# A change to a kernel

A Trainium2 kernel in raw Bass. Each change is traced through the code before it is run; then its result is given, and at the end why.

## The inputs

From the reference program:

~~~python
kernel_name = 'mk_gps_d2_gnn_r16_a80ff8'
~~~

The reference program's inputs, by name, type and shape:

~~~text
x: float32 [6250, 256]
src: int32 [100000]
dst: int32 [100000]
edge_weight: float32 [100000]
L0_gnn_w1: float32 [256, 256]
L0_gnn_gamma1: float32 [256]
L0_gnn_beta1: float32 [256]
L0_gnn_w2: float32 [256, 256]
L0_gnn_eps_weight: float32 [1]
L0_gnn_gamma_h: float32 [256]
L0_gnn_beta_h: float32 [256]
L0_mix_wq: float32 [256, 256]
L0_mix_bq: float32 [256]
L0_mix_wk: float32 [256, 256]
L0_mix_bk: float32 [256]
L0_mix_wv: float32 [256, 256]
L0_mix_bv: float32 [256]
L0_mix_wo: float32 [256, 256]
L0_mix_bo: float32 [256]
L0_ffn_router_w: float32 [32, 256]
L0_ffn_router_b: float32 [32]
L0_ffn_W1: float32 [32, 256, 64]
L0_ffn_b1: float32 [32, 64]
L0_ffn_W2: float32 [32, 64, 256]
L0_ffn_b2: float32 [32, 256]
L1_gnn_W1: float32 [256, 256]
L1_gnn_b1: float32 [256]
L1_gnn_W2: float32 [256, 256]
L1_gnn_b2: float32 [256]
L1_mix_W_qk: float32 [2, 256, 256]
L1_mix_b_qk: float32 [2, 256]
L1_mix_W_v: float32 [256, 256]
L1_mix_b_v: float32 [256]
L1_mix_gamma: float32 [256]
L1_mix_beta: float32 [256]
L1_ffn_W_fx: float32 [256, 512]
L1_ffn_b_fx: float32 [512]
L1_ffn_W_x: float32 [256, 512]
L1_ffn_b_x: float32 [512]
L1_ffn_W_slice: float32 [64, 64]
L1_ffn_b_slice: float32 [64]
L1_ffn_W_q: float32 [64, 64]
L1_ffn_W_k: float32 [64, 64]
L1_ffn_W_v: float32 [64, 64]
L1_ffn_W_out: float32 [512, 256]
L1_ffn_b_out: float32 [256]
L1_ffn_temperature: float32 [1, 8, 1, 1]
~~~

## The kernel

This version passes the check below. Parts that the changes do not touch are left out, as marked.

~~~python
from contextlib import ExitStack
import concourse.bass as bass
from concourse import mybir
F32 = mybir.dt.float32
I32 = mybir.dt.int32
BF16 = mybir.dt.bfloat16
ALU = mybir.AluOpType
ACT = mybir.ActivationFunctionType
AX = mybir.AxisListType
N, E, D = 6250, 100000, 256
P = 128
C = D // P
BODY = 2 * P
FULL = N // BODY
LAST = N - FULL * BODY
NTILE = 2 * FULL + 1
# ... lines 17 to 33 left out
def wait(eng, sem, value, gate=None):
    if isinstance(value, int):
        if value > 0:
            eng.wait_ge(sem, value)
        return
    eng.wait_ge(sem, value)
    if gate is not None:
        eng.sem_inc(gate, 1)
# ... lines 42 to 45 left out
def rows(ap, i, tiles, width=None):
    if len(tiles) == 2:
        return ap[bass.ds(i * BODY, BODY), :].rearrange("(j p) d -> p j d", p=P)
    return ap[FULL * BODY:N, :].rearrange("(j p) d -> p j d", j=1)
# ... lines 50 to 71 left out
    def sem(self, name):
        if name in POOL_DMA:
            return self.pool_dma(name)
        s = self.ctx.enter_context(self.nc.semaphore(name + self.tag))
        self.sems.append(s)
        return s
    def pool_dma(self, name):
        return self.kit.ctx.enter_context(self.nc.semaphore(name + self.tag))
    def sb(self, name, shape, dt=F32):
        return self.ctx.enter_context(self.nc.sbuf_tensor(name + self.tag, shape, dt))
# ... lines 82 to 87 left out
def halves(ap):
    return ap.rearrange("p (c n) -> p c n", c=C)
# ... lines 90 to 93 left out
        self.first, self.last = n == 0, n == FULL
        self.tiles = (LAST,) if self.last else (P, P)
# ... lines 96 to 98 left out
        for step, lag in steps:
            if 0 <= p - lag <= FULL:
                step(Unit(p - lag))
def free(eng, sem, u, step=1, gate=None):
    wait(eng, sem, (u.n - (SLOTS - 1)) * step, gate)
class Slots:
    def __init__(self, st, name, shape, dt=F32, dma=None):
# ... lines 106 to 123 left out
class PipedNorm:
    def __init__(self, st, tag, src, width=D, dma="pool", xn=None):
# ... lines 126 to 130 left out
        self.xn = xn if xn is not None else Slots(st, f"pxn{tag}", [P, 2, width], dma=dma)
# ... lines 132 to 134 left out
    def moments(self, dve, u):
# ... lines 136 to 157 left out
def stage_setup(nc, kit, a, d):
    k = kit
    with Stage(nc, kit) as st:
# ... lines 161 to 171 left out
        step = st.sem("step")
# ... lines 173 to 324 left out
def stage_front(nc, kit, a, d):
    k = kit
    with Stage(nc, kit) as st:
        x = Slots(st, "x", [P, 2, D], dma="sp")
        nm = PipedNorm(st, "a", x, D)
        turned, own_done, gsp, gpool = (st.sem(n) for n in "turned own_done gsp gpool".split())
        with nc.Block() as block:
# ... lines 332 to 345 left out
            def _(dve):
                def moments(u):
# ... lines 348 to 361 left out
            def _(pe):
                def turn(u):
                    wait(pe, nm.xn_done, u.n + 1)
                    free(pe, own_done, u)
                    pe_turn(k, pe, k.bank[u.j], nm.xn[u], u.tiles, turned)
# ... lines 367 to 373 left out
def chunks(ap):
    return ap[:, 0:C * P].rearrange("p (c n) -> p c n", c=C)
class LinearAttention:
    XN = 3
    UNITS = FULL + 1
    MIX = 20
    longest, follows = 1, False
    def __init__(self, st, a, d):
        k = self.k = st.kit
        self.a, self.d = a, d
        self.xn = [st.sb(f"side_xn{j}", [P, 2, D + 1]) for j in range(self.XN)]
        self.x = [st.sb(f"side_x{j}", [P, 2, D]) for j in range(self.XN)]
        self.xnT = st.sb("side_xnT", [P, C, BODY])
# ... lines 387 to 389 left out
        self.e, self.nr, self.s = (st.sb("side_" + n, [P, C, BODY]) for n in ("e", "nr", "s"))
# ... lines 391 to 393 left out
        self.loaded = [st.sem(f"side_loaded{j}") for j in range(self.XN)]
        (self.one, self.turned, self.xnT_done, self.key_psum, self.z_done, self.ez_done, self.kf_done, self.summed,
         self.a_read, self.a_turned, self.at_done, self.kv_psum, self.masked, self.m0_psum, self.m0_done) = (
            st.sem("side_" + n) for n in "one turned xnT_done key_psum z_done ez_done kf_done summed a_read a_turned at_done kv_psum masked m0_psum m0_done".split())
        (self.q_psum, self.e_done, self.q_done, self.nrm_psum, self.nr_done, self.qn_done, self.mix_psum,
         self.s_done, self.back, self.half, self.xm_done, self.sent) = (
            st.sem("side_" + n) for n in "q_psum e_done q_done nrm_psum nr_done qn_done mix_psum s_done back half xm_done sent".split())
        M, key, once = self.MIX, self.key, self.once
# ... lines 402 to 417 left out
    def once(self, at, step):
        return lambda i, w: step() if i == at else None
    def engine(self, sp=None, act=None, dve=None, pe=None):
        self.e_sp, self.e_act, self.e_dve, self.e_pe = sp, act, dve, pe
        if dve is not None:
            for t in self.xn:
                dve.memset(t[:, :, D:D + 1], 1.0).then_inc(self.one, 1)
    def tiles(self, u):
        return (P, P) if u < FULL else (LAST,)
    def buffer(self, v):
        return (self.UNITS + v) % self.XN
    def has_loaded(self, eng, v):
        eng.wait_ge(self.loaded[self.buffer(v)], 32 * (v // self.XN + 1))
# ... lines 431 to 435 left out
    def move_keys(self, n):
        sp, j, tiles = self.e_sp, n % self.XN, self.tiles(n)
        wait(sp, self.summed, n - self.XN + 1)
        sp.dma_start(self.xn[j][0:tiles[0], 0:len(tiles), 0:D], rows(self.d.xn, n, tiles)).then_inc(self.keys_loaded[j], 16)
    def move_mix(self, v):
        sp, j, tiles = self.e_sp, self.buffer(v), self.tiles(v)
        w, n = tiles[0], len(tiles)
        if v < self.XN:
            wait(sp, self.summed, self.UNITS + v - self.XN + 1)
        wait(sp, self.xm_done, v - self.XN + 1)
        sp.dma_start(self.xn[j][0:w, 0:n, 0:D], rows(self.d.xn, v, tiles)).then_inc(self.loaded[j], 16)
        sp.dma_start(self.x[j][0:w, 0:n, :], rows(self.a["x"], v, tiles)).then_inc(self.loaded[j], 16)
        if v >= self.XN - 1:
            self.send(v - self.XN + 1)
    def send(self, v):
        sp, tiles = self.e_sp, self.tiles(v)
        sp.wait_ge(self.xm_done, v + 1)
        sp.dma_start(rows(self.d.xm, v, tiles), self.xm[0:tiles[0], 0:len(tiles), :]).then_inc(self.sent, 16)
# ... lines 454 to 459 left out
    def turn_unit(self, n, xn, tiles):
        pe, k = self.e_pe, self.k
        wait(pe, self.xnT_done, n)
        pe_turn(k, pe, k.bank[2], xn, tiles, self.turned)
    def copy_unit(self, n, size):
        act = self.e_act
        wait(act, self.turned, n + 1)
        act.activation(self.xnT[:, :, 0:size], halves(self.k.bank[2][:])[:, :, 0:size], ACT.Copy).then_inc(self.xnT_done, 1)
    def turn_key(self, u, tiles):
        self.e_pe.wait_ge(self.keys_loaded[u % self.XN], 16 * (u // self.XN + 1))
        self.turn_unit(u, self.xn[u % self.XN], tiles)
    def copy_key(self, u, tiles):
        wait(self.e_act, self.key_psum, u)
        self.copy_unit(u, sum(tiles))
    def keys(self, u, tiles):
        pe, k = self.e_pe, self.k
        wait(pe, self.xnT_done, u + 1)
        wait(pe, self.z_done, u)
        for j, w in enumerate(tiles):
            for c in range(C):
                ins = pe.matmul(k.bank[5][0:w, j * D:(j + 1) * D], self.xnT[:, c, j * P:j * P + w], k.wkv0[:, c, 0:D], start=(c == 0), stop=(c == C - 1))
        ins.then_inc(self.key_psum, 1)
    def key_bias(self, u, tiles):
        dve, k, w, n = self.e_dve, self.k, tiles[0], len(tiles)
        wait(dve, self.key_psum, u + 1)
        wait(dve, self.kf_done, u - 1)
        dve.tensor_tensor(self.z[u % 2][0:w, 0:n, :], k.bank[5][0:w, 0:n * D].rearrange("p (j d) -> p j d", d=D),
                          k.bkv0[0:w, 0:D].rearrange("p (a d) -> p a d", a=1).to_broadcast([w, n, D]), ALU.add).then_inc(self.z_done, 1)
    def exp_key(self, u, tiles):
        act, w, n = self.e_act, tiles[0], len(tiles)
        z = self.z[u % 2][0:w, 0:n, :]
        wait(act, self.z_done, u + 1)
# ... lines 492 to 494 left out
    def key_features(self, u, tiles):
        dve, w, n, j = self.e_dve, tiles[0], len(tiles), u % 2
        wait(dve, self.ez_done, u + 1)
        wait(dve, self.summed, u - 1)
        dve.scalar_tensor_tensor(out=self.kf[j][0:w, 0:n, :], in0=self.ez[j][0:w, 0:n, :], scalar=1.0, in1=self.z[j][0:w, 0:n, :], op0=ALU.min, op1=ALU.add).then_inc(self.kf_done, 1)
    def sums(self, u, tiles):
        pe, k = self.e_pe, self.k
        if u == 0:
            pe.wait_ge(self.one, self.XN)
# ... lines 504 to 508 left out
        ins.then_inc(self.summed, 1)
    def read_A(self):
        dve, k = self.e_dve, self.k
        dve.wait_ge(self.summed, self.UNITS)
# ... lines 513 to 518 left out
    def turn_A(self):
        pe, k = self.e_pe, self.k
        pe.wait_ge(self.a_read, 1)
        pe.wait_ge(self.xnT_done, self.UNITS)
        pe.wait_ge(self.z_done, self.UNITS)
# ... lines 524 to 528 left out
    def copy_AT(self):
        dve, k = self.e_dve, self.k
        dve.wait_ge(self.a_turned, 1)
        for bank, o in ((2, 0), (5, 1)):
# ... lines 533 to 561 left out
    def turn(self, v, _):
        if v < self.UNITS:
            self.has_loaded(self.e_pe, v)
            self.turn_unit(self.UNITS + v, self.xn[self.buffer(v)], self.tiles(v))
    def copy_xnT(self, v, _):
        if v < self.UNITS:
            self.e_act.wait_ge(self.key_psum, self.UNITS)
            wait(self.e_act, self.q_psum, v)
            self.copy_unit(self.UNITS + v, sum(self.tiles(v)))
    def query(self, v, _):
# ... lines 572 to 574 left out
        wait(pe, self.xnT_done, self.UNITS + v + 1)
        wait(pe, self.e_done, v)
# ... lines 577 to 580 left out
    def exp(self, v, _):
# ... lines 582 to 591 left out
        ins.then_inc(self.e_done, 1)
    def features(self, v, _):
# ... lines 594 to 596 left out
        wait(dve, self.e_done, v + 1)
# ... lines 598 to 608 left out
    def normalise(self, v, _):
        if v >= self.UNITS:
            return
        dve, k, q, n = self.e_dve, self.k, self.q[v % 2], sum(self.tiles(v))
        nr = self.nr[:, :, 0:n]
        wait(dve, self.nrm_psum, v + 1)
        dve.tensor_scalar(nr, halves(k.bank[4][:])[:, :, 0:n], 1e-6, None, ALU.add).then_inc(self.nr_done, 1)
# ... lines 616 to 619 left out
    def mix(self, v, _):
        if v >= self.UNITS:
            return
        pe, k, n = self.e_pe, self.k, sum(self.tiles(v))
# ... lines 624 to 626 left out
        for o in range(C):
            for c in range(C):
                ins = pe.matmul(k.bank[5][:, o * BODY:o * BODY + n], k.m0[:, c, o * P:(o + 1) * P], self.q[v % 2][:, c, 0:n], start=(c == 0), stop=(c == C - 1))
        ins.then_inc(self.mix_psum, 1)
    def add_bias(self, v, _):
        if v >= self.UNITS:
            return
        act, k, n = self.e_act, self.k, sum(self.tiles(v))
        wait(act, self.mix_psum, v + 1)
        wait(act, self.back, v)
        for c in range(C):
            ins = act.activation(self.s[:, c, 0:n], k.bank[5][:, c * BODY:c * BODY + n], ACT.Identity, bias=k.boc[:, c:c + 1])
        ins.then_inc(self.s_done, 1)
    def turn_back(self, v, _):
        if v >= self.UNITS:
            return
        pe, k = self.e_pe, self.k
        wait(pe, self.s_done, v + 1)
        wait(pe, self.half, v)
        for j, w in enumerate(self.tiles(v)):
            for c in range(C):
                ins = pe.transpose(k.bank[6][0:w, j * D + c * P:j * D + (c + 1) * P], self.s[:, c, j * P:j * P + w], k.ident[:])
        ins.then_inc(self.back, 1)
    def sum(self, v, _):
        if v >= self.UNITS:
            return
        dve, k, j, tiles = self.e_dve, self.k, self.buffer(v), self.tiles(v)
        w, n = tiles[0], len(tiles)
        xm = self.xm[0:w, 0:n, :]
        wait(dve, self.back, v + 1)
        self.has_loaded(dve, v)
        wait(dve, self.sent, 16 * v)
        dve.tensor_tensor(xm, k.bank[6][0:w, 0:n * D].rearrange("p (j d) -> p j d", d=D), self.x[j][0:w, 0:n, :], ALU.add).then_inc(self.half, 1)
        wait(dve, self.half, v + 1)
        dve.tensor_tensor(xm, xm, self.xn[j][0:w, 0:n, 0:D], ALU.add).then_inc(self.xm_done, 1)
class Between:
    XN, T, SENT = 3, 3, 5
    KEYS = FULL + 1
    FIRST = KEYS // 2 + 2
    longest, follows = 4, True
    def __init__(self, st, a, d):
        k = self.k = st.kit
        self.d = d
# ... lines 670 to 702 stand in the diff
    def engine(self, sp=None, act=None, dve=None, pe=None):
        self.e_sp, self.e_act, self.e_dve, self.e_pe = sp, act, dve, pe
        if dve is not None:
            for t in self.xn:
                dve.memset(t[:, :, D:D + 1], 1.0).then_inc(self.one, 1)
    def tiles(self, u):
        return (P, P) if u < FULL else (LAST,)
    def load(self, n):
        sp, j, u, before = self.e_sp, n % self.XN, n % self.KEYS, n - self.XN
        tiles = self.tiles(u)
        if before >= self.KEYS:
            wait(sp, self.summed, before - self.KEYS + 1)
        else:
            wait(sp, self.turned, before + 1)
        sp.dma_start(self.xn[j][0:tiles[0], 0:len(tiles), 0:D], rows(self.d.xn, u, tiles)).then_inc(self.loaded[j], 16)
    def move(self, i, w):
# ... lines 719 to 728 stand in the diff
        sp.dma_start(tile_rows(self.d.t2, i, w), self.t[i % self.T][0:w, :]).then_inc(self.stored[i % self.T], 16)
    def sp_end(self, sp):
        for i in range(NTILE - self.SENT, NTILE):
            self.send(i)
        for j in range(self.T):
            sp.wait_ge(self.stored[j], 16 * ((NTILE - 1 - j) // self.T + 1))
    def turn_unit(self, n, u):
        pe, k = self.e_pe, self.k
        pe.wait_ge(self.loaded[n % self.XN], 16 * (n // self.XN + 1))
        wait(pe, self.xnT_done, n)
        pe_turn(k, pe, k.bank[2], self.xn[n % self.XN], self.tiles(u), self.turned)
    def copy_unit(self, n, u):
        act, size = self.e_act, sum(self.tiles(u))
        wait(act, self.turned, n + 1)
        act.activation(self.xnT[:, :, 0:size], halves(self.k.bank[2][:])[:, :, 0:size], ACT.Copy).then_inc(self.xnT_done, 1)
    def max_turn(self, h):
        return lambda i, w: self.turn_unit(2 * i + h, 2 * i + h) if 2 * i + h < self.KEYS else None
    def max_copy(self, h):
        def step(i, w):
            u = 2 * i + h
            if u < self.KEYS:
                wait(self.e_act, self.key_psum, u)
                self.copy_unit(u, u)
        return step
    def max_keys(self, h):
        def step(i, w):
            u = 2 * i + h
            if u >= self.KEYS:
# ... lines 757 to 784 stand in the diff
    def spread(self):
        pe, k = self.e_pe, self.k
        pe.wait_ge(self.mb_done, 1)
        for c in range(C):
            ins = pe.matmul(k.bank[4][:, c * P:(c + 1) * P], self.mb[:, c, :], k.ident[:], start=True, stop=True)
        ins.then_inc(self.mb_psum, 1)
    def shift(self):
# ... lines 792 to 831 stand in the diff
        if u >= self.KEYS:
            return
        pe, k = self.e_pe, self.k
        if u == 0:
# ... lines 836 to 845 stand in the diff
        at = slice(i * P, i * P + w)
        wait(dve, self.t_psum, i - 1)
        dve.tensor_tensor(self.h[i % 2][:, :, 0:w], k.accT[:, :, at], over_halves(k.dinv[:, at], w), ALU.mult).then_inc(self.scaled, 1)
    def relu(self, i, w):
        act, k, h = self.e_act, self.k, self.h[i % 2]
        wait(act, self.scaled, i + 1)
        for c in range(C):
            ins = act.activation(h[:, c, 0:w], h[:, c, 0:w], ACT.Relu, bias=k.bg1c[:, c:c + 1])
        ins.then_inc(self.h_done, 1)
    def product(self, i, w):
        pe, k = self.e_pe, self.k
        wait(pe, self.h_done, i + 1)
        wait(pe, self.own_done, i)
        for c in range(C):
            ins = pe.matmul(k.bank[6][0:w, 0:D], self.h[i % 2][:, c, 0:w], k.wg2[:, c, :], start=(c == 0), stop=(c == C - 1))
        ins.then_inc(self.t_psum, 1)
    def scale_t(self, i, w):
        act, k = self.e_act, self.k
        wait(act, self.t_psum, i + 1)
        wait(act, self.stored[i % self.T], 16 * (i // self.T))
        wait(act, self.t_turned, i - self.T + 1)
        act.activation(self.t[i % self.T][0:w, :], k.bank[6][0:w, 0:D], ACT.Copy, scale=k.wdeg[0:w, i:i + 1]).then_inc(self.t_done, 1)
    def turn_t(self, i, w):
        pe, k = self.e_pe, self.k
        wait(pe, self.t_done, i + 1)
        for c in range(C):
            ins = pe.transpose(k.bank[6][:, c * P:c * P + w], self.t[i % self.T][0:w, c * P:(c + 1) * P], k.ident[0:w, 0:w])
        ins.then_inc(self.t_turned, 1)
    def own(self, i, w):
        dve, k = self.e_dve, self.k
        wait(dve, self.t_turned, i + 1)
        dve.tensor_copy(k.accT[:, :, i * P:i * P + w], chunks(k.bank[6])[:, :, 0:w]).then_inc(self.own_done, 1)
    def vec(self, ins):
        self.n_vec += 1
        ins.then_inc(self.lam_vec, 1)
        self.e_dve.wait_ge(self.lam_vec, self.n_vec)
    def divide(self):
        dve, k = self.e_dve, self.k
        self.n_vec = 0
        dve.wait_ge(self.summed, self.KEYS)
        for c in range(C):
            self.vec(dve.reciprocal(self.rsum[:, c:c + 1], k.bank[4 + c][:, D:D + 1]))
            self.vec(dve.tensor_scalar(self.A[:, c, :], k.bank[4 + c][:, 0:D], self.rsum[:, c:c + 1], None, ALU.mult))
# ... lines 889 to 895 stand in the diff
        ins.then_inc(self.a_turned, 1)
    def copy_AT(self):
        dve, k = self.e_dve, self.k
        dve.wait_ge(self.a_turned, 1)
        for o in range(C):
            ins = dve.tensor_copy(self.AT[:, o, :], k.bank[2 + o][:, 0:D])
        self.vec(ins)
    def values(self):
        pe, k = self.e_pe, self.k
        pe.wait_ge(self.lam_vec, 5)
        for c in range(C):
            for o in range(C):
                ins = pe.matmul(k.bank[4 + c][:, 0:D], self.AT[:, o, c * P:(c + 1) * P], k.wkv1[:, o, D:2 * D], start=(o == 0), stop=(o == C - 1))
        ins.then_inc(self.lam_psum, 1)
    def moments(self):
        dve, k = self.e_dve, self.k
# ... lines 912 to 916 left out
    def deviation(self):
        act, k = self.e_act, self.k
        act.wait_ge(self.lam_vec, 11)
        act.activation(self.dev[:], self.mean_var[:, :, 1], ACT.Sqrt, bias=k.eps[:]).then_inc(self.dev_done, 1)
    def normalise(self):
        dve, k = self.e_dve, self.k
# ... lines 923 to 930 left out
    def queries(self):
        pe, k = self.e_pe, self.k
# ... lines 933 to 939 left out
    def copy_mq(self):
        dve, k = self.e_dve, self.k
# ... lines 942 to 945 left out
class Slices:
    XN, LG, SENT = 4, 4, 7
    longest, follows = 5, True
    def __init__(self, st, a, d):
        k = self.k = st.kit
        self.d = d
        self.xn = [st.sb(f"side_xn{j}", [P, D]) for j in range(self.XN)]
        self.loaded = [st.sem(f"side_loaded{j}") for j in range(self.XN)]
        self.xnT = k.ks[:]
# ... lines 955 to 961 left out
        self.mx = [st.sb(f"side_mx{j}", [P, HEADS]) for j in range(2)]
        self.tot = st.sb("side_tot", [P, HEADS])
        (self.scaled, self.h_done, self.turned2, self.xnT_done, self.mixed, self.x3_half, self.x3_done, self.stat_done, self.mv_done, self.sd_done, self.rs_done,
         self.xn3_done, self.turned3, self.xnT3_done, self.lg_psum, self.lg_done, self.mx_done, self.sub_done, self.e_done,
         self.tot_done, self.sw_done, self.summed, self.sw_turned, self.swT_done) = (
            st.sem("side_" + n) for n in ("scaled h_done turned2 xnT_done mixed x3_half x3_done stat_done mv_done sd_done rs_done "
# ... lines 968 to 972 left out
    def engine(self, sp=None, act=None, dve=None, pe=None):
        self.e_sp, self.e_act, self.e_dve, self.e_pe = sp, act, dve, pe
    def has_loaded(self, eng, i):
        eng.wait_ge(self.loaded[i % self.XN], 16 * (i // self.XN + 1))
# ... lines 977 to 982 left out
    def move(self, i, w):
        sp, d, j = self.e_sp, self.d, i % self.XN
        wait(sp, self.x3_done, i - self.XN + 1)
        sp.dma_start(self.xn[j][0:w, :], tile_rows(d.xn, i, w)).then_inc(self.loaded[j], 16)
# ... lines 987 to 989 left out
        sp, w = self.e_sp, width(i)
# ... lines 991 to 997 left out
    def scale(self, i, w):
# ... lines 999 to 1001 left out
        dve.tensor_tensor(self.h[i % 2][:, :, 0:w], k.accT[:, :, at], over_halves(k.dinv[:, at], w), ALU.mult).then_inc(self.scaled, 1)
    def relu(self, i, w):
        act, k, h = self.e_act, self.k, self.h[i % 2]
        wait(act, self.scaled, i + 1)
        for c in range(C):
            ins = act.activation(h[:, c, 0:w], h[:, c, 0:w], ACT.Relu, bias=k.bg2c[:, c:c + 1])
        ins.then_inc(self.h_done, 1)
# ... lines 1009 to 1016 left out
    def copy_xnT2(self, i, w):
# ... lines 1018 to 1020 left out
        act.activation(self.xnT[:, :, 0:w], chunks(self.k.bank[2])[:, :, 0:w], ACT.Copy).then_inc(self.xnT_done, 1)
    def mix(self, i, w):
        pe, k = self.e_pe, self.k
        wait(pe, self.xnT_done, i + 1)
        wait(pe, self.h_done, i + 1)
# ... lines 1026 to 1030 left out
    def combine(self, i, w):
# ... lines 1032 to 1034 left out
        dve.scalar_tensor_tensor(out=x3, in0=chunks(self.xn[j])[0:w, :, :], scalar=k.dev2[0:w, i:i + 1], in1=chunks(k.bank[2])[0:w, :, :], op0=ALU.mult, op1=ALU.add).then_inc(self.x3_half, 1)
        wait(dve, self.x3_half, i + 1)
        dve.scalar_tensor_tensor(out=x3, in0=x3, scalar=k.mean2[0:w, i:i + 1], in1=chunks(k.bmq)[0:w, :, :], op0=ALU.add, op1=ALU.add).then_inc(self.x3_done, 1)
# ... lines 1038 to 1049 left out
    def normalise(self, i, w):
# ... lines 1051 to 1055 left out
        wait(dve, self.summed, i - self.LG + 1)
# ... lines 1057 to 1063 left out
    def copy_xnT3(self, i, w):
# ... lines 1065 to 1067 left out
        act.activation(self.xnT3[i % 2][:, :, 0:w], chunks(self.k.bank[2])[:, :, 0:w], ACT.Copy).then_inc(self.xnT3_done, 1)
# ... lines 1069 to 1076 left out
    def below_max(self, i, w):
        dve, k, lg, mx = self.e_dve, self.k, self.lg[i % self.LG], self.mx[i % 2]
        wait(dve, self.lg_psum, i + 1)
        wait(dve, self.summed, i - self.LG + 1)
# ... lines 1081 to 1083 left out
        dve.tensor_reduce(mx[0:w, :], self.heads(lg, w), AX.X, ALU.max).then_inc(self.mx_done, 1)
        wait(dve, self.mx_done, i + 1)
        dve.tensor_tensor(self.heads(lg, w), self.heads(lg, w), self.over(mx, w), ALU.subtract).then_inc(self.sub_done, 1)
    def exp(self, i, w):
        act, lg = self.e_act, self.lg[i % self.LG]
        wait(act, self.sub_done, i + 1)
        act.activation(lg[0:w, :], lg[0:w, :], ACT.Exp).then_inc(self.e_done, 1)
    def weights(self, i, w):
        dve, lg = self.e_dve, self.lg[i % self.LG]
        wait(dve, self.e_done, i + 1)
        wait(dve, self.sw_done, i)
        dve.tensor_reduce(self.tot[0:w, :], self.heads(lg, w), AX.X, ALU.add).then_inc(self.tot_done, 1)
# ... lines 1096 to 1099 left out
    def sums(self, i, w):
        pe, k, lg = self.e_pe, self.k, self.lg[i % self.LG]
        wait(pe, self.sw_done, i + 1)
        last = i == NTILE - 1
# ... lines 1104 to 1107 left out
        ins.then_inc(self.summed, 1)
# ... lines 1109 to 1115 left out
    def copy_swT(self, i, w):
# ... lines 1117 to 1119 left out
        act.activation(self.swT[i % 2][:, :, 0:w], self.k.bank[6][:].rearrange("p (q n) -> p q n", n=P)[:, :, 0:w], ACT.Copy).then_inc(self.swT_done, 1)
# ... lines 1121 to 1400 left out
def stage_gnn_first(nc, kit, a, d):
    k = kit
    with Stage(nc, kit) as st:
# ... lines 1404 to 1411 left out
        z_done, kept, stat_done = (st.sem(s) for s in ("z_done", "kept", "stat_done"))
# ... lines 1413 to 1418 left out
        with nc.Block() as block:
            @block.sync
            def _(sp):
                def first(dst, src):
# ... lines 1423 to 1547 left out
def stage_gnn_second(nc, kit, a, d):
    k = kit
    with Stage(nc, kit) as st:
# ... lines 1551 to 1553 left out
        h_done, u_done, kept, stat_done, spread = (st.sem(s) for s in ("h_done", "u_done", "kept", "stat_done", "spread"))
# ... lines 1555 to 1625 left out
def stage_route(nc, kit, a, d):
    k = kit
    LASTT = NTILE - 1
    with Stage(nc, kit) as st:
        flat = lambda t: t.rearrange("p a b -> p (a b)")
        wide = [P, NTILE, EXPERTS]
        one = st.sb("one", wide, BF16)
# ... lines 1633 to 1636 left out
        with Stage(nc, kit) as sr:
# ... lines 1638 to 1640 left out
            xnT = Slots(sr, "xnT", [P, C, BODY])
            lgall = sr.sb("lgall", wide)
            eq = sr.sb("eq", wide)
            mx = sr.sb("mx", [P, NTILE])
            first = sr.sb("first", [P, NTILE])
# ... lines 1646 to 1658 left out
            r_done, back, x1_done, turned, xnT_done, lg_psum, lg_done, ranked, one_done, placed, counted, slot_done, numbered, tab_done, tab_turned, widened = (
# ... lines 1660 to 1670 left out
            with nc.Block() as block:
# ... lines 1672 to 1698 left out
                def _(act):
                    def relu(u):
# ... lines 1701 to 1704 left out
                    def copy_xnT(u):
                        wait(act, turned, u.n + 1)
                        free(act, lg_psum, u)
                        act.activation(xnT[u][:, :, 0:u.wt], halves(k.bank[u.n % 2][:])[:, :, 0:u.wt], ACT.Copy).then_inc(xnT_done, 1)
# ... lines 1709 to 1788 left out
                def _(pe):
# ... lines 1790 to 1796 left out
                    def turn(u):
                        wait(pe, nm.xn_done, u.n + 1)
                        wait(pe, xnT_done, u.n - 1)
                        pe_turn(k, pe, k.bank[u.n % 2], nm.xn[u], u.tiles, turned)
# ... lines 1801 to 1830 left out
def stage_experts(nc, kit, a, d, one, rank, tstart, tails):
# ... lines 1832 to 1834 left out
    with Stage(nc, kit) as st:
# ... lines 1836 to 1848 left out
        padded, turned, xT_done, hid, h_done, out_psum, y_done = (st.sem(n) for n in "padded turned xT_done hid h_done out_psum y_done".split())
        pages = d.xs.rearrange("(n p) d -> n p d", p=P)
        def tiles(eng, *steps):
            for p in range(SORTED + max(lag for _, lag in steps)):
                for step, lag in steps:
                    if 0 <= p - lag < SORTED:
                        step(p - lag)
        with nc.Block() as block:
# ... lines 1857 to 1878 left out
            def _(pe):
                pe.wait_ge(padded, 2 * DEEP + 2)
                def turn(t):
                    r, j = t % DEEP, t % 2
                    wait(pe, x_loaded[r], 16 * (t // DEEP + 1))
                    wait(pe, xT_done, t - 1)
                    for c in range(C):
                        ins = pe.transpose(k.bank[j][:, c * P:(c + 1) * P], xt[r][:, c::C], k.ident[:])
                    ins.then_inc(turned, 1)
# ... lines 1888 to 1943 left out
def stage_second_front(nc, kit, a, d):
    k = kit
    with Stage(nc, kit) as st:
# ... lines 1947 to 1949 left out
        xnT = Slots(st, "xnT", [P, C, BODY])
# ... lines 1951 to 1953 left out
        x2_done, turned, xnT_done, t_psum, t_done, t_turned, own_done, gsp, gpool, gact = (
            st.sem(n) for n in "x2_done turned xnT_done t_psum t_done t_turned own_done gsp gpool gact".split())
        with nc.Block() as block:
            @block.sync
            def _(sp):
# ... lines 1959 to 1964 left out
                def store_t(u):
                    wait(sp, t_done, u.n + 1, gsp)
# ... lines 1967 to 1998 left out
            def _(act):
                def copy_xnT(u):
                    wait(act, turned, u.n + 1)
                    free(act, t_psum, u)
                    act.activation(xnT[u][:, :, 0:u.wt], halves(k.bank[0][:])[:, :, 0:u.wt], ACT.Copy).then_inc(xnT_done, 1)
                def own(u):
                    wait(act, t_turned, u.n + 1)
                    act.activation(k.accT[:, :, bass.ds(u.n * BODY, u.wt)], halves(k.bank[3][:])[:, :, 0:u.wt], ACT.Copy).then_inc(own_done, 1)
                def scale(u):
                    t.sent(act, u)
                    free(act, t_turned, u)
                    wait(act, t_psum, u.n + 1, gact)
                    for j, w in enumerate(u.tiles):
                        ins = act.activation(t[u][0:w, j, :], k.bank[1][0:w, j * D:(j + 1) * D], ACT.Copy, scale=k.wdeg[0:w, bass.ds(u.n * 2 + j, 1)])
                    ins.then_inc(t_done, 1)
                pipeline(act, (copy_xnT, 3), (own, 5), (scale, 4))
            @block.tensor
            def _(pe):
                def turn(u):
                    wait(pe, nm.xn_done, u.n + 1)
                    wait(pe, xnT_done, u.n)
                    pe_turn(k, pe, k.bank[0], nm.xn[u], u.tiles, turned)
                def products(u):
                    wait(pe, xnT_done, u.n + 1)
                    wait(pe, t_done, u.n)
# ... lines 2024 to 2026 left out
                    ins.then_inc(t_psum, 1)
                def turn_t(u):
                    wait(pe, t_done, u.n + 1)
                    wait(pe, own_done, u.n)
                    pe_turn(k, pe, k.bank[3], t[u], u.tiles, t_turned)
                pipeline(pe, (turn, 3), (turn_t, 5), (products, 4))
def stage_heads(nc, kit, a, d):
# ... lines 2034 to 2036 left out
    with Stage(nc, kit) as st:
        Tt = st.sb("Tt", [P, NC4, D + 1])
        T = st.sb("T", [P, C, HS])
# ... lines 2040 to 2042 left out
        t_read, t_turned, t_out = st.sem("t_read"), st.sem("t_turned"), st.sem("t_out")
        with nc.Block() as block:
            @block.vector
            def _(dve):
# ... lines 2047 to 2055 left out
                dve.wait_ge(t_turned, 1)
# ... lines 2057 to 2060 left out
            def _(pe):
# ... lines 2062 to 2066 left out
                ins.then_inc(t_turned, 1)
# ... lines 2068 to 2072 left out
        (raw_psum, tok_done, qkv_psum, qk_done, v_done, att_psum, max_done, sub_done, exp_done, tot_done,
         att_turned, atT_done, o_psum, oT_done, m_psum, m_done, moved) = (
            st.sem(n) for n in ("raw_psum tok_done qkv_psum qk_done v_done att_psum max_done sub_done exp_done tot_done "
# ... lines 2076 to 2081 left out
        with nc.Block() as block:
# ... lines 2083 to 2114 left out
            def _(dve):
# ... lines 2116 to 2120 left out
                dve.tensor_reduce(peak[:], by_head(b[5]), AX.X, ALU.max).then_inc(max_done, 1)
                dve.wait_ge(max_done, 1)
                dve.tensor_tensor(at[:], by_head(b[5]), each(peak), ALU.subtract).then_inc(sub_done, 1)
                dve.wait_ge(exp_done, 1)
                dve.tensor_reduce(tot[:], at[:], AX.X, ALU.add).then_inc(tot_done, 1)
# ... lines 2126 to 2140 left out
            def _(act):
                act.wait_ge(qkv_psum, 2)
                act.activation(kT[:], by_head(b[3]), ACT.Copy).then_inc(qk_done, 1)
                act.wait_ge(qkv_psum, 3)
                act.activation(vv[:], by_head(b[4]), ACT.Copy).then_inc(v_done, 1)
# ... lines 2146 to 2152 left out
def stage_out(nc, kit, a, d, out):
# ... lines 2154 to 2156 left out
    with Stage(nc, kit) as st:
        swT = Slots(st, "swT", [P, 2, HS], dma="sp")
        y = Slots(st, "y", [P, 2, D], dma="pool")
        y_psum, a_done, y_done, gpool = (st.sem(n) for n in "y_psum a_done y_done gpool".split())
        with nc.Block() as block:
            @block.sync
            def _(sp):
                def load(u):
                    free(sp, y_psum, u)
                    at = u.n * BODY
                    if u.last:
                        cut = lambda t: t.rearrange("p (q n) -> p q n", n=P)[:, :, 0:LAST]
                        sp.dma_start(cut(swT[u][:, 0, :]), cut(d.swT[at:at + P, :])).then_inc(swT.sem[u.j], 16)
                    else:
                        sp.dma_start(swT[u][:], d.swT[at:at + BODY, :].rearrange("(j p) n -> p j n", p=P)).then_inc(swT.sem[u.j], 16)
# ... lines 2172 to 2180 left out
            def _(dve):
                def add(u):
# ... lines 2183 to 2188 left out
                    for j, w in enumerate(u.tiles):
                        t = 2 * u.n + j
                        ins = dve.tensor_tensor(chunks(y[u][:, j, :])[0:w, :, :], chunks(y[u][:, j, :])[0:w, :, :], k.accT[0:w, :, t * P:(t + 1) * P], ALU.add)
# ... lines 2192 to 2194 left out
            def _(pe):
                def product(u):
                    swT.landed(pe, u)
                    wait(pe, a_done, u.n - 3)
                    for j, w in enumerate(u.tiles):
# ... lines 2200 to 2202 left out
                pipeline(pe, (product, 0))
def build(nc, a, out):
    HS = HEADS * SLICES
    with ExitStack() as ctx:
        k, d = Kit(), Kit()
        k.ctx, k.stages = ctx, 0
        def sb(name, shape, dt=F32):
            return ctx.enter_context(nc.sbuf_tensor(name, shape, dt))
        def dram(name, shape, dt=F32):
            return nc.dram_tensor("d_" + name, shape, dt).ap()
        k.bank = [ctx.enter_context(nc.psum_tensor(f"bank{b}", [P, 512], F32)) for b in range(8)]
        d.xn = dram("xn", [N, D])
        d.xm = dram("xm", [N, D])
        d.xs = dram("xs", [EXPERTS * REGION * P, D])
# ... lines 2217 to 2222 stand in the diff
        d.deg = dram("deg", [2, NTILE * P])
        d.acc = dram("acc", [NTILE * P, AW], F32)
        k.ident = sb("ident", [P, P])
        k.tri = sb("tri", [P, P])
        k.hmask = sb("hmask", [P, P])
        k.ones = sb("ones", [P, P])
        k.iota_i = sb("iota_i", [P, P], I32)
        k.iota = sb("iota", [P, P])
        k.eps = sb("eps", [P, 1])
        k.mhalf = sb("mhalf", [P, 2])
        k.wq0 = sb("wq0", [P, C, D])
        k.w1T = sb("w1T", [P, C, D])
        k.w2T = sb("w2T", [P, C, D])
# ... lines 2236 to 2267 left out
        with ExitStack() as early:
# ... lines 2269 to 2273 left out
            stage_aggregate(nc, k, a, d, d.xn, LinearAttention, count=True)
# ... lines 2275 to 2277 left out
        k.wkv1 = sb("wkv1", [P, C, 2 * D])
# ... lines 2279 to 2331 left out
~~~

## The check

Each version is built for the chip and then run in the instruction-level simulator with its race detector on. The run must end, and the outputs must be finite and agree with the reference within bounds. A version can fail by a data race, a semaphore race, a deadlock, NaN or inf, wrong values, a read of memory that it has not written, or a refusal by the build. The simulator fills memory that was never written with NaN and refuses most reads of bytes that still belong to an earlier tile. The race detector takes semaphore waits and drains, with what follows from them, as order. Queue order serves between TensorE's matmuls and transposes, except in the row-tile case below; on another engine it does not order a compute instruction's write after an earlier compute instruction's read, whatever the distance. It also counts as data races, when nothing orders them, two engines on one PSUM bank and 32-partition quadrant, reads included; two matmuls from different row tiles of one tiling mode into one bank and quadrant; and two Pool instructions in which different Q7 cores both read or both write the same 16 partitions, the cores being counted from each operand's start partition. A wait on an engine's compute instruction covers its earlier compute instructions. Most reads of SBUF or PSUM bytes last written under another tensor's name are refused, padding included.

## Change 1, to the kernel above

~~~diff
--- before.py
+++ after.py
@@ -670,33 +670,34 @@
         self.xn = [st.sb(f"side_xn{j}", [P, 2, D + 1]) for j in range(self.XN)]
         self.loaded = [st.sem(f"side_loaded{j}") for j in range(self.XN)]
         self.xnT = st.sb("side_xnT", [P, C, BODY])
-        self.z = st.sb("side_z", [P, 2, D])
+        self.z = [st.sb(f"side_z{j}", [P, 2, D]) for j in range(2)]
+        self.key_moved = [st.sem(f"side_key_moved{j}") for j in range(2)]
         self.h = [chunks(k.wq0[:, c, :]) for c in range(C)]
         self.t = [st.sb(f"side_t{j}", [P, D]) for j in range(self.T)]
         self.stored = [st.sem(f"side_stored{j}") for j in range(self.T)]
         self.A, self.AT, self.qb, self.lam = k.m0, k.wg1, k.ks, st.sb("lam", [P, C, D])
         self.mean_var, self.lam_stat = st.sb("lam_mv", [P, C, 2]), st.sb("lam_stat", [P, C, 6])
         self.rsum, self.dev, self.scl, self.shf = (st.sb("lam_" + n, [P, C]) for n in "rsum dev scl shf".split())
-        (self.one, self.turned, self.xnT_done, self.k_psum, self.z_done, self.e_done, self.summed,
+        (self.one, self.turned, self.xnT_done, self.z_done, self.e_done, self.summed,
          self.scaled, self.h_done, self.t_psum, self.t_done, self.t_turned, self.own_done) = (
-            st.sem("side_" + n) for n in "one turned xnT_done k_psum z_done e_done summed scaled h_done t_psum t_done t_turned own_done".split())
-        self.kmax = st.sb("kmax", [P, C, self.KEYS])
+            st.sem("side_" + n) for n in "one turned xnT_done z_done e_done summed scaled h_done t_psum t_done t_turned own_done".split())
+        self.kmax = st.sb("kmax", [P, 2, D])
         self.mx, self.mb = st.sb("mx", [P, C]), st.sb("mb", [P, C, P])
-        self.key_psum, self.max_done, self.mx_done, self.mb_done, self.mb_psum, self.shift_done = (
-            st.sem("side_" + n) for n in "key_psum max_done mx_done mb_done mb_psum shift_done".split())
+        self.key_psum, self.max_done, self.key_kept, self.max_turned, self.mx_done, self.mb_done, self.mb_psum, self.shift_done = (
+            st.sem("side_" + n) for n in "key_psum max_done key_kept max_turned mx_done mb_done mb_psum shift_done".split())
         self.lam_vec, self.a_turned, self.lam_psum, self.dev_done, self.mq_psum = (
             st.sem(n) for n in "lam_vec a_turned lam_psum dev_done mq_psum".split())
         first = self.FIRST
         end = first + self.KEYS + 1
-        self.pe = {0: [(self.max_turn(0), 0), (self.turn, first)],
+        self.pe = {0: [(self.max_turn(0), 0)],
                    2: [(self.turn_t, 3), (self.once(end + 2, self.turn_A), 0), (self.once(end + 4, self.values), 0), (self.once(end + 7, self.queries), 0)],
-                   4: [(self.max_keys(0), 0), (self.keys, first)], 6: [(self.sum, first + 1)], 8: [(self.max_turn(1), 0)],
-                   10: [(self.product, 2), (self.once(first - 1, self.spread), 0)], 12: [(self.max_keys(1), 0)]}
-        self.act = {0: [(self.scale_t, 3)], 2: [(self.max_copy(0), 0), (self.copy_xnT, first)], 3: [(self.once(end + 5, self.deviation), 0)], 6: [(self.relu, 2)],
-                    10: [(self.max_copy(1), 0)], 13: [(self.exp, first)]}
-        self.dve = {(0, "a"): [(self.greatest(1), 1), (self.once(first - 1, self.greatest_of_all), 0), (self.once(first, self.shift), 0)],
+                   4: [(self.max_keys(0), 0), (self.once(first - 1, self.turn_max), 0)], 6: [(self.sum, first + 1)], 8: [(self.max_turn(1), 0)],
+                   10: [(self.product, 2)], 12: [(self.max_keys(1), 0)], 15: [(self.once(first - 1, self.spread), 0)]}
+        self.act = {0: [(self.scale_t, 3)], 2: [(self.max_copy(0), 0)], 3: [(self.once(end + 5, self.deviation), 0)], 4: [(self.keep(1), 1)], 6: [(self.relu, 2)],
+                    10: [(self.max_copy(1), 0)], 11: [(self.keep(0), 0)], 13: [(self.exp, first)]}
+        self.dve = {(0, "a"): [(self.greatest(1), 1), (self.once(first - 1, self.greater_half), 0), (self.once(first, self.shift), 0)],
                     (0, "b"): [(self.scale, 2), (self.own, 3)],
-                    (1, "a"): [(self.greatest(0), 0), (self.add_bias, first), (self.once(end + 1, self.divide), 0), (self.once(end + 3, self.copy_AT), 0), (self.once(end + 4, self.moments), 0),
+                    (1, "a"): [(self.greatest(0), 0), (self.once(first - 1, self.greatest_of_all), 0), (self.add_bias, first), (self.once(end + 1, self.divide), 0), (self.once(end + 3, self.copy_AT), 0), (self.once(end + 4, self.moments), 0),
                                (self.once(end + 6, self.normalise), 0), (self.once(end + 8, self.copy_mq), 0)]}
     def once(self, at, step):
         return lambda i, w: step() if i == at else None
@@ -719,10 +720,25 @@
         for n in (2 * i, 2 * i + 1):
             if n < self.KEYS:
                 self.load(n)
+        for n in (2 * i - 2, 2 * i - 1):
+            if 0 <= n < self.KEYS:
+                self.store_keys(n)
         if 0 <= i - self.FIRST + 1 < self.KEYS:
             self.load(self.KEYS + i - self.FIRST + 1)
+            self.load_keys(i - self.FIRST + 1)
         if i >= self.SENT:
             self.send(i - self.SENT)
+    def store_keys(self, u):
+        sp, tiles = self.e_sp, self.tiles(u)
+        wait(sp, self.key_kept, u + 1)
+        sp.dma_start(rows(self.d.keys, u, tiles), self.z[u % 2][0:tiles[0], 0:len(tiles), :]).then_inc(self.key_moved[u % 2], 16)
+    def load_keys(self, u):
+        sp, tiles = self.e_sp, self.tiles(u)
+        if u < 2:
+            for j in range(2):
+                sp.wait_ge(self.key_moved[j], 16 * ((self.KEYS + 1 - j) // 2))
+        wait(sp, self.summed, u - 1)
+        sp.dma_start(self.z[u % 2][0:tiles[0], 0:len(tiles), :], rows(self.d.keys, u, tiles)).then_inc(self.key_moved[u % 2], 16)
     def send(self, i):
         sp, w = self.e_sp, width(i)
         sp.wait_ge(self.t_done, i + 1)
@@ -757,28 +773,55 @@
                 return
             pe, k, n = self.e_pe, self.k, sum(self.tiles(u))
             wait(pe, self.xnT_done, u + 1)
-            wait(pe, self.max_done, u)
-            for o in range(C):
+            wait(pe, self.key_kept, u)
+            for j, w in enumerate(self.tiles(u)):
                 for c in range(C):
-                    ins = pe.matmul(k.bank[3][:, o * BODY:o * BODY + n], k.wkv1[:, c, o * P:(o + 1) * P], self.xnT[:, c, 0:n], start=(c == 0), stop=(c == C - 1))
+                    ins = pe.matmul(k.bank[3][0:w, j * D:(j + 1) * D], self.xnT[:, c, j * P:j * P + w], k.wkv1[:, c, 0:D], start=(c == 0), stop=(c == C - 1))
             ins.then_inc(self.key_psum, 1)
+        return step
+    def keep(self, h):
+        def step(i, w):
+            u = 2 * i + h
+            if u < self.KEYS:
+                act, k, tiles = self.e_act, self.k, self.tiles(u)
+                wait(act, self.key_psum, u + 1)
+                wait(act, self.key_moved[u % 2], 16 * (u // 2))
+                wait(act, self.max_done, u - 1)
+                n = len(tiles)
+                act.activation(self.z[u % 2][0:tiles[0], 0:n, :], k.bank[3][0:tiles[0], 0:n * D].rearrange("p (j d) -> p j d", d=D), ACT.Copy).then_inc(self.key_kept, 1)
         return step
     def greatest(self, h):
         def step(i, w):
             u = 2 * i + h
             if u >= self.KEYS:
                 return
-            dve, n = self.e_dve, sum(self.tiles(u))
-            wait(dve, self.key_psum, u + 1)
-            dve.tensor_reduce(self.kmax[:, :, u:u + 1], halves(self.k.bank[3][:])[:, :, 0:n], AX.X, ALU.max).then_inc(self.max_done, 1)
+            dve, tiles = self.e_dve, self.tiles(u)
+            w, n = tiles[0], len(tiles)
+            keys, most = self.z[u % 2][0:w, 0:n, :], self.kmax[0:w, 0:n, :]
+            wait(dve, self.key_kept, u + 1)
+            wait(dve, self.max_done, u)
+            if u == 0:
+                dve.tensor_copy(most, keys).then_inc(self.max_done, 1)
+            else:
+                dve.tensor_tensor(most, keys, most, ALU.max).then_inc(self.max_done, 1)
         return step
+    def greater_half(self):
+        dve = self.e_dve
+        dve.wait_ge(self.max_done, self.KEYS)
+        dve.tensor_tensor(self.kmax[:, 0, :], self.kmax[:, 0, :], self.kmax[:, 1, :], ALU.max).then_inc(self.mx_done, 1)
+    def turn_max(self):
+        pe, k = self.e_pe, self.k
+        pe.wait_ge(self.mx_done, 1)
+        for c in range(C):
+            ins = pe.transpose(k.bank[4][:, c * P:(c + 1) * P], self.kmax[:, 0, c * P:(c + 1) * P], k.ident[:])
+        ins.then_inc(self.max_turned, 1)
     def greatest_of_all(self):
         dve, k = self.e_dve, self.k
-        dve.wait_ge(self.max_done, self.KEYS)
-        dve.tensor_reduce(self.mx[:], self.kmax[:], AX.X, ALU.max).then_inc(self.mx_done, 1)
-        dve.wait_ge(self.mx_done, 1)
+        dve.wait_ge(self.max_turned, 1)
+        dve.tensor_reduce(self.mx[:], chunks(k.bank[4]), AX.X, ALU.max).then_inc(self.mx_done, 1)
+        dve.wait_ge(self.mx_done, 2)
         dve.tensor_tensor(self.mx[:], self.mx[:], k.bk1c[:], ALU.add).then_inc(self.mx_done, 1)
-        dve.wait_ge(self.mx_done, 2)
+        dve.wait_ge(self.mx_done, 3)
         for c in range(C):
             ins = dve.tensor_scalar(self.mb[:, c, :], k.ones[:], self.mx[:, c:c + 1], None, ALU.mult)
         ins.then_inc(self.mb_done, 1)
@@ -792,40 +835,21 @@
         dve, k = self.e_dve, self.k
         dve.wait_ge(self.mb_psum, 1)
         dve.tensor_tensor(k.bkv1[:, 0:D], k.bk1row[:], k.bank[4][:, 0:D], ALU.subtract).then_inc(self.shift_done, 1)
-    def turn(self, u, _):
-        if u < self.KEYS:
-            self.turn_unit(self.KEYS + u, u)
-    def copy_xnT(self, u, _):
-        if u < self.KEYS:
-            wait(self.e_act, self.key_psum, self.KEYS)
-            wait(self.e_act, self.k_psum, u)
-            self.copy_unit(self.KEYS + u, u)
-    def keys(self, u, _):
-        if u >= self.KEYS:
-            return
-        pe, k = self.e_pe, self.k
-        wait(pe, self.xnT_done, self.KEYS + u + 1)
-        wait(pe, self.max_done, self.KEYS)
-        wait(pe, self.z_done, u)
-        for j, w in enumerate(self.tiles(u)):
-            for c in range(C):
-                ins = pe.matmul(k.bank[3][0:w, j * D:(j + 1) * D], self.xnT[:, c, j * P:j * P + w], k.wkv1[:, c, 0:D], start=(c == 0), stop=(c == C - 1))
-        ins.then_inc(self.k_psum, 1)
     def add_bias(self, u, _):
         if u >= self.KEYS:
             return
         dve, k, tiles = self.e_dve, self.k, self.tiles(u)
         w, n = tiles[0], len(tiles)
-        wait(dve, self.k_psum, u + 1)
-        wait(dve, self.summed, u)
+        z = self.z[u % 2][0:w, 0:n, :]
+        dve.wait_ge(self.key_moved[u % 2], 16 * ((self.KEYS + 1 - u % 2) // 2 + u // 2 + 1))
         dve.wait_ge(self.shift_done, 1)
-        dve.tensor_tensor(self.z[0:w, 0:n, :], k.bank[3][0:w, 0:n * D].rearrange("p (j d) -> p j d", d=D),
+        dve.tensor_tensor(z, z,
                           k.bkv1[0:w, 0:D].rearrange("p (a d) -> p a d", a=1).to_broadcast([w, n, D]), ALU.add).then_inc(self.z_done, 1)
     def exp(self, u, _):
         if u >= self.KEYS:
             return
         act, tiles = self.e_act, self.tiles(u)
-        z = self.z[0:tiles[0], 0:len(tiles), :]
+        z = self.z[u % 2][0:tiles[0], 0:len(tiles), :]
         wait(act, self.z_done, u + 1)
         act.activation(z, z, ACT.Exp).then_inc(self.e_done, 1)
     def sum(self, u, _):
@@ -836,10 +860,11 @@
             pe.wait_ge(self.one, self.XN)
             pe.wait_ge(self.shift_done, 1)
         wait(pe, self.e_done, u + 1)
+        pe.wait_ge(self.loaded[(self.KEYS + u) % self.XN], 16 * ((self.KEYS + u) // self.XN + 1))
         last = u == self.KEYS - 1
         for j, w in enumerate(self.tiles(u)):
             for c in range(C):
-                ins = pe.matmul(k.bank[4 + c][:, 0:D + 1], self.z[0:w, j, c * P:(c + 1) * P], self.xn[(self.KEYS + u) % self.XN][0:w, j, :], start=(u == 0 and j == 0), stop=last)
+                ins = pe.matmul(k.bank[4 + c][:, 0:D + 1], self.z[u % 2][0:w, j, c * P:(c + 1) * P], self.xn[(self.KEYS + u) % self.XN][0:w, j, :], start=(u == 0 and j == 0), stop=last)
         ins.then_inc(self.summed, 1)
     def scale(self, i, w):
         dve, k = self.e_dve, self.k
@@ -889,7 +914,7 @@
     def turn_A(self):
         pe, k = self.e_pe, self.k
         pe.wait_ge(self.lam_vec, 4)
-        pe.wait_ge(self.xnT_done, 2 * self.KEYS)
+        pe.wait_ge(self.xnT_done, self.KEYS)
         for c in range(C):
             for o in range(C):
                 ins = pe.transpose(k.bank[2 + o][:, c * P:(c + 1) * P], self.A[:, c, o * P:(o + 1) * P], k.ident[:])
@@ -2217,6 +2242,7 @@
         d.ys = dram("ys", [SORTED * P, D])
         d.x1 = dram("x1", [N, D])
         d.t1 = dram("t1", [N, D])
+        d.keys = dram("keys", [N, D])
         d.t2 = dram("t2", [N, D])
         d.dst = dram("dst", [NG * GE], I32)
         d.swT = dram("swT", [NTILE * P, HS], F32)
~~~

### Trace

1. The hunks, in order.
- Constructor: `z` becomes two tensors [P, 2, D]. `key_moved[0..1]` is new. `k_psum` goes; `key_kept` and `max_turned` arrive. `kmax` becomes [P, 2, D]. The tables lose `turn`, `copy_xnT` and `keys`, and gain `keep`, `greater_half` and `turn_max`; `spread` moves to PE slot 15.
- `move`: adds `store_keys` and `load_keys` on SP, between `z` and DRAM `d.keys`.
- `max_keys`: bank 3 now holds keys with rows on partitions; it waits on `key_kept`. `keep` copies bank 3 to `z`, and `greatest` folds `z` into `kmax`.
- `greater_half`, `turn_max` (bank 4) and `greatest_of_all` replace the old reduction.
- `add_bias`, `exp`, `sum`: use `z[u % 2]`; `sum` gains a wait on `loaded`.
- `turn_A`: its `xnT_done` threshold becomes KEYS.
- `build`: `d.keys` [N, D].

2. Constants. FULL = 24, LAST = 106, KEYS = 25, NTILE = 49, FIRST = 14, end = 40. Units 0 to 23 have two tiles of 128 rows; unit 24 has one tile of 106.

3. Space. The second `z` adds 2048 bytes per partition, and `kmax` grows from 2·25·4 = 200 to 2048. That is about 3.9 KB; the total cannot be formed from the printed lines. No verdict comes from it.

4. Is the max phase live? At iteration i, `max_turn(0)` turns unit 2i and ACT slot 2 copies it, waiting on `key_psum` 2i, given by `max_keys(1)` in iteration i-1. ACT slot 4 then runs `keep(1)` for u = 2i-1, so `key_kept` reaches 2i, which PE slot 4 needs for unit 2i. ACT slot 11 keeps unit 2i after `max_done` 2i-1, given by DVE (1,"a") of iteration i-1. SP issues loads 2i and 2i+1 before it waits on `key_kept` 2i for the stores. No cycle shows in the printed side steps. The main SP steps are left out.

5. Can PE and ACT meet on bank 3? The matmuls for u wait on `key_kept` u, and `keep` waits on `key_psum` u+1. DVE no longer reads the bank. For u = 24 `keep` reads 106 partitions and n = 1, exactly what the matmul wrote. The accesses alternate.

6. `z` in the max phase. `keep(u)` overwrites the slot of u-2. It waits on `key_moved[u % 2]` at 16·(u//2): for u = 2 that is 16 (store 0), for u = 24 it is 192 (even stores 0 to 22). It also waits on `max_done` u-1: for u = 24 that is 23, so units 0 to 22 have been read. Both readers, the store DMA and DVE, are covered here.

7. Does a shared `key_moved` count mislead? `store_keys(u)` issues after `key_kept` u+1, whose `keep` required the preceding same-parity store in full. One store per semaphore is in flight, so each threshold means that those transfers landed; the Trainium skill's DMA page requires the full 16 per transfer.

8. `kmax`. Unit 0 writes all 128 partitions and both halves. Each later update waits on `max_done` u, so same-engine order is explicit. Unit 24 touches 106 rows of half 0 and leaves valid maxima elsewhere. `greater_half` waits on 25. `turn_max` transposes a full [128,128] block per c into bank 4 columns 0 to 255, and the reduction over `chunks(k.bank[4])` yields [P, C] maxima over nodes. The `mx_done` values 1, 2, 3 match the three operations. `spread` writes bank 4 only after `mb_done`, which follows the read.

9. DRAM reload. At SP i = 13, `store_keys(24)` is issued, then `load(25)`, then `load_keys(0)`. The last waits on `key_moved[0]` ≥ 16·13 = 208 and `key_moved[1]` ≥ 16·12 = 192. There are 13 even and 12 odd stores, so all of `d.keys` has landed before it is read back.

10. Who else still uses `z[0]` when `load_keys(0)` writes it? DVE's `greatest(24)` reads it: `keys = self.z[u % 2][0:w, 0:n, :]`, released by `wait(dve, self.key_kept, u + 1)`, value 25. The store of unit 24 is released by the same `key_kept` 25. Thus DVE's read and SP's store, followed by SP's load, branch from one event.
`load_keys(0)` has no wait on `max_done`, and `wait(sp, self.summed, u - 1)` is -1, which `wait` skips. The store's completion says nothing about DVE.

11. Does another SP wait close this? `load(25)` has before = 22 and waits on `turned` 23, a PE value from earlier. `send(8)` comes after `load_keys(0)`; the previous `send(7)` waits on `t_done` 8, from ACT iteration 10. `greatest(24)` is in DVE iteration 12, and cannot precede `key_kept` 25, so nothing reached through ACT's `keep(24)` can cover it. `greater_half` waits on `max_done` 25, but on DVE, and signals PE through `mx_done`, not SP. A wait by the aggregate's own SP steps could cover it; those lines are left out, and no printed line does.

12. The same question for `load_keys(1)` into `z[1]` at SP i = 14. Its waits are the same stores, with `summed` 0 skipped. `greatest(23)` read `z[1]`; `keep(24)` required only `max_done` 23, which covers unit 22. `load(26)` waits on `turned` 24. Again no printed edge from DVE's last read to the DMA write. From u = 2 on, `summed` u-1 closes the reuse through `sum`, `exp` and `add_bias`.

13. Remaining counts. `add_bias(0)` waits on 16·14 = 224, `add_bias(1)` on 16·13 = 208, and `add_bias(24)` on 16·26 = 416: each equals all stores plus loads through that unit. In-place add and exp are ordered by `z_done` and `e_done`. `sum` now waits on `loaded` itself, replacing the removed `turn` as the cover for `xn`. `load(28)` waits on `summed` 1, the reader of `xn[1]` for n = 25. `load(27)` waits on `turned` 25, the last turn.

14. `turn_A` writes banks 2 and 3. `xnT_done` 25 covers the last bank 2 read, and `lam_vec` 4 follows `summed` 25, hence every bank 3 read by `keep`. DRAM name `keys` is written before it is read. Operands are SBUF or PSUM for ACT and DVE, and SBUF for DMA.

15. Weighing. Counts, values and banks agree. The lead finding is a DMA write of `z[0]` in `load_keys(0)` unordered with DVE's read in `greatest(24)`, with `z[1]` and `greatest(23)` a second case. The store round trip makes real corruption unlikely, but the detector goes by order, not time. The forecast is a data race, with the unseen SP steps of the aggregate as the doubt.

Verdict before the run: it fails with a data race (chance of passing: 24 in 100).

### Result

The version failed with a data race.

~~~text
RaceCondition: Single-core race (core 0)
WRITE(side_z0_10) without proper synchronization with prior op READ(side_z0_10) which is DVE instruction #1987, but this WRITE is only synchronized with DVE instructions through #1985. The current op is SDMA packets on HWDGE queue of SP (qSPDynamicHW) engines 0,1,2,3,4,5,6,7,8,9,10,11,12,13,14,15 (#532 on engine 0).
Prior Instruction I-28659 : DVE TensorTensor wait:S[side_max_done_10]>=24 out=[dt.float32@kmax_10_set:[[512, 106], [1, 256]]] in=[dt.float32@side_z0_10_set:[[512, 106], [1, 256]], dt.float32@kmax_10_set:[[512, 106], [1, 256]]] op=AluOpType.max  update:S[side_max_done_10]++1
Current Instruction I-23408 :  SP DMACopy wait:S[side_key_moved1_10]>=192 out=[dt.float32@side_z0_10_set:[[512, 128], [256, 2], [1, 256]]] in=[dt.float32@d_keys_set:[[256, 128], [32768, 2], [1, 256]]] queue=qSPDynamicHW mode=Copy oob_is_err=True cce_op=AluOpType.bypass single_packet=False ant_dge_precooked=True  update:S[side_key_moved0_10]+=16
~~~

## Trying a fix

Step 10 found this: instruction #1987 is `greatest(24)`, waiting for `side_max_done_10` >= 24 and reading `side_z0_10`; the SP DMA is `load_keys(0)`, behind `side_key_moved1_10` >= 192. One SP wait for `max_done` at KEYS supplies the order, and covers step 12's `load_keys(1)` too.

~~~diff
--- before.py
+++ after.py
@@ -738,4 +738,5 @@
             for j in range(2):
                 sp.wait_ge(self.key_moved[j], 16 * ((self.KEYS + 1 - j) // 2))
+            wait(sp, self.max_done, self.KEYS)
         wait(sp, self.summed, u - 1)
         sp.dma_start(self.z[u % 2][0:tiles[0], 0:len(tiles), :], rows(self.d.keys, u, tiles)).then_inc(self.key_moved[u % 2], 16)
~~~

`max_done` reaches 25 only after `greatest(24)`, and that covers `greatest(23)`, so both first reloads follow the last DVE reads. DVE gives the count in iteration 12 and SP asks in iteration 13, so no printed cycle arises. Later, `load_keys(u)` waits on `summed` u-1, which PE gives in the same iteration 13 + u; left-out SP steps could turn that into a deadlock. The printed waits favour a pass. Chance of passing: 83 in 100.

The patched version passed the check.

The run confirms that the wait for `max_done` at 25 removes the race without a deadlock; a chip did not run the patched version. It cures the fault: the wait orders the write after the very read that the message names.

## Why change 1 failed

The rule comes from the check, and from the architecture page of the Trainium skill: engines are independent, and unsynchronised access to the same memory is a real hazard. Before the change no DMA wrote `z`: DVE filled it in `add_bias`, after `wait(dve, self.summed, u)`, and the maxima were read from bank 3. A chip is exposed too. The store's round trip leaves DVE some time for its read, but nothing bounds how late DVE comes to it. The run shows the missing order, and no wrong value.

The trace in hindsight. Step 10 decided it, and step 11 ruled out the printed SP waits. The doubt in steps 11 and 15 is settled: the left-out SP lines supply no edge that covers `greatest(24)`. Step 12's finding is false, and with it the second case of step 15. It looked only at the direct waits of `keep(24)`. On ACT `keep(24)` follows `relu(10)`, whose wait for `scaled` 11 is met by DVE's `scale(10)`, issued after `greatest(23)` in DVE iteration 12. SP's wait for `key_kept` 25 in `store_keys(24)` therefore carries the order back past `greatest(23)`, and `load_keys(1)` has no race. This takes the slots in the order of their numbers; the lines that run them are left out. The message fits: SP is ordered after DVE instructions through #1985, two short of `greatest(24)`. The last sentence of step 10 is too broad for the same reason: the store is issued behind `key_kept` 25, so its completion does follow DVE's `scale(10)`, though not `greatest(24)`. In step 5, "DVE no longer reads the bank" holds only while bank 3 carries keys: `copy_AT` reads that bank later, after `a_turned` 1. Steps 9, 11 and 13 hold in their counts: 208 and 192, `turned` 23 for `load(25)`, `t_done` 8 for `send(7)`, and 224, 208 and 416 in `add_bias`.

To carry over. When a change adds a DMA that writes a buffer, such as a reload after a store, check that the write is ordered after every other reader of those bytes, by its own wait or through the waits before it. The store's completion covers the store and what the store was issued behind, but not a reader released by the same event. A warm-up wait whose threshold is zero or less covers nothing.
